# A change to a kernel

A Trainium2 kernel in raw Bass. Each change is traced through the code before it is run; then its result is given, and at the end why.

## The inputs

From the reference program:

~~~python
kernel_name = 'mk_macaron_d1_jaxref_r4_0c7779'
~~~

The reference program's inputs, by name, type and shape:

~~~text
L0_attn_x: float32 [4, 1024, 256]
L0_attn_W_dq: float32 [256, 64]
L0_attn_W_uq: float32 [64, 256]
L0_attn_W_dkv: float32 [256, 64]
L0_attn_W_uk: float32 [64, 256]
L0_attn_W_uv: float32 [64, 256]
L0_attn_W_o: float32 [256, 256]
L0_ffn_gate_weight: float32 [8, 256]
L0_ffn_gate_up_proj: float32 [8, 512, 256]
L0_ffn_down_proj: float32 [8, 256, 256]
L0_ffn_similarity_matrix: float32 [8, 8]
~~~

## The kernel

This version passes the check below. Parts that the changes do not touch are left out, as marked.

~~~python
from contextlib import ExitStack
import concourse.bass as bass
from concourse import mybir
F32 = mybir.dt.float32
F32R = mybir.dt.float32r
BF16 = mybir.dt.bfloat16
F16 = mybir.dt.float16
I32 = mybir.dt.int32
ALU = mybir.AluOpType
ACT = mybir.ActivationFunctionType
AX_X = mybir.AxisListType.X
P = 128
B, S, D = 4, 1024, 256
N = B * S
NT = N // P
DC = D // P
E = 8
EP = P // 4
F = 256
EW = 2 * F + D
# ... lines 21 to 24 left out
H, DK, DL = 16, 16, 64
HG = 4
# ... lines 27 to 33 left out
PARTS = 3
# ... lines 35 to 42 left out
ST_BANKS = 3
AHEAD = 11
READER_LATENCY = 1000
def wait(eng, sem, value):
    if not isinstance(value, int) or value > 0:
        eng.wait_ge(sem, value)
def hold(eng, sem, value, T):
    wait(eng, sem, value)
    if not isinstance(value, int):
        eng.sem_inc(T.holds_passed[eng.engine], 1)
class Chain:
    def __init__(self, eng, sem):
        self.eng, self.sem, self.n = eng, sem, 0
    def link(self, ins):
        self.n += 1
        ins.then_inc(self.sem, 1)
        self.eng.wait_ge(self.sem, self.n)
class Mem:
    def __init__(self, nc, ctx, tag):
        self.nc, self.ctx, self.tag = nc, ctx, tag
    def sb(self, name, shape, dt=F32):
        return self.ctx.enter_context(self.nc.sbuf_tensor(f"{self.tag}_{name}", shape, dt))
    def ps(self, name, shape, dt=F32):
        return self.ctx.enter_context(self.nc.psum_tensor(f"{self.tag}_{name}", shape, dt))
    def sem(self, name):
        return self.ctx.enter_context(self.nc.semaphore(f"{self.tag}_{name}"))
# ... lines 69 to 97 stand in the diff
        ln = LayerNorm(nc, T, M)
        CH = NT // U
        raw, inv = M.sb("raw", [P, 2, U, H, OW]), M.sb("inv", [P, 2, U, H])
        att = M.sb("att", [P, 2, U, H, DK])
        aT = M.sb("aT", [P, U, DC, P])
        xn = M.sb("xn", [P, 2, U, D])
        xT = M.sb("xT", [P, DC, U, P])
        lT = M.sb("lT", [P, P])
        psA, psW, psT, psL = ([M.ps(f"{n}{i}", [P, 512]) for i in range(2)] for n in ("psA", "psW", "psT", "psL"))
        xn_stored = [M.sem(f"xn_stored{b}") for b in range(2)]
        xn_ready, t_done, xT_ready, l_done, l_copied = (M.sem(n) for n in ("xn_ready", "t_done", "xT_ready", "l_done", "l_copied"))
        xn_view = xn_dram.rearrange("(n p) d -> p n d", p=P)
        attended = o_dram is not None
        if attended:
            raw_loaded = [M.sem(f"raw_loaded{b}") for b in range(2)]
            inv_ready, att_ready, at_done, aT_ready, w_done, added = (
                M.sem(n) for n in ("inv_ready", "att_ready", "at_done", "aT_ready", "w_done", "added"))
            o_view = o_dram.rearrange("(n p) w -> p n w", p=P)
        block = ctx.enter_context(nc.Block())
        def row(c, s):
            return x[:, bass.ds(c * U + s, 1), :].rearrange("p a d -> p (a d)")
        def steps(eng, step):
            def has(c):
                return lambda d: not isinstance(c, int) or 0 <= c + d < CH
            for c in range(-2, 2):
                step(c, c % 2, has(c))
            with eng.Fori(1, CH // 2 - 1) as it:
                for b in range(2):
                    step(it * 2 + b, b, has(it))
            for c in range(CH - 2, CH + 2):
                step(c, c % 2, has(c))
        @block.sync
        def _(sp):
            def load(c, b):
                sp.dma_start(raw[:, b].rearrange("p n h w -> p n (h w)"), o_view[:, bass.ds(c * U, U), :]).then_inc(raw_loaded[b], 16)
            def step(c, b, has):
                if attended and has(4):
                    hold(sp, att_ready, c * U + (2 * U + U), T)
                    load(c + 4, b)
                if has(0):
                    hold(sp, xn_ready, c * U + U, T)
# ... lines 139 to 145 stand in the diff
                loads(sp, pair)
            if attended:
                for b in range(2):
                    load(b, b)
            for c in range(-2, 2):
                step(c, c % 2, lambda d: 0 <= c + d < CH)
            with sp.Fori(1, CH // 2 - 2) as it:
                for b in range(2):
# ... lines 154 to 159 stand in the diff
        def _(pool):
            def step(c, b, has):
                if attended and has(2):
                    a = c + 2
                    hold(pool, inv_ready, a + 1, T)
                    hold(pool, at_done, c * U + U, T)
# ... lines 166 to 173 stand in the diff
            def step(c, b, has):
                if attended and has(2):
                    dve.wait_ge(raw_loaded[b], (c // 2) * 16 + 32)
                    wait(dve, att_ready, c * U + U)
                    nc.vector.reciprocal(inv[:, b], raw[:, b, :, :, DK]).then_inc(inv_ready, 1)
                if not has(0):
                    return
                for s in range(U):
                    if attended:
# ... lines 183 to 185 left out
                        if s:
                            hold(dve, added, n, T)
                            ln.tile_stats(s - 1, x[:, bass.ds(n - 1, 1), :])
                    else:
# ... lines 190 to 192 left out
                        ln.tile_stats(s, x[:, bass.ds(c * U + s, 1), :])
                if attended:
                    hold(dve, added, c * U + U, T)
                    ln.tile_stats(U - 1, x[:, bass.ds(c * U + U - 1, 1), :])
# ... lines 197 to 205 left out
        def _(pe):
# ... lines 207 to 209 left out
            def project(c, s):
                n = c * U + s
                pe.wait_ge(aT_ready, n + 1)
                wait(pe, added, n - 1)
# ... lines 214 to 216 left out
            def turn_att(c, b, s):
                n = c * U + s
                pe.wait_ge(att_ready, n + 1)
                wait(pe, aT_ready, n - 1)
# ... lines 221 to 224 left out
            def turn(c, b, s):
                n = c * U + s
                pe.wait_ge(xn_ready, n + 1)
                wait(pe, xT_ready, n - 1)
# ... lines 229 to 231 left out
            def scores(c):
                pe.wait_ge(xT_ready, c * U + U)
                for k in range(DC):
                    for s in range(U):
                        ins = nc.tensor.matmul(psL[0][s * EP:(s + 1) * EP, 0:P], T.gateT[:, k, :], xT[:, k, s, :],
                                               start=(k == 0), stop=(k == DC - 1))
                ins.then_inc(l_done, 1)
            def turn_scores(c):
                pe.wait_ge(l_copied, c * 2 + 1)
                nc.tensor.transpose(psL[1][:, 0:P], lT[:], T.ident[:]).then_inc(l_done, 1)
            def step(c, b, has):
                if has(-2):
                    scores(c - 2)
                for s in range(U):
                    if attended and has(0):
                        project(c, s)
                    if attended and has(1):
                        turn_att(c + 1, 1 - b, s)
                    if has(-1):
                        turn(c - 1, 1 - b, s)
                    if has(-2) and s == 1:
# ... lines 253 to 255 left out
        def _(act):
            def step(c, b, has):
                if has(-2):
                    act.wait_ge(l_done, c * 2 - 3)
                    nc.scalar.copy(lT[:], psL[0][:, 0:P]).then_inc(l_copied, 1)
                for s in range(U):
                    if attended and has(1):
                        n = (c + 1) * U + s
                        act.wait_ge(at_done, n + 1)
                        wait(act, w_done, n + 1 - U)
                        nc.scalar.copy(aT[:, s], psA[s % 2][:, 0:D].rearrange("p (k t) -> p k t", k=DC)).then_inc(aT_ready, 1)
                    if has(-1):
                        n = (c - 1) * U + s
                        act.wait_ge(t_done, n + 1)
                        wait(act, l_done, c * 2 - 3)
                        nc.scalar.copy(xT[:, :, s, :], psT[s % 2][:, 0:D].rearrange("p (k t) -> p k t", k=DC)).then_inc(xT_ready, 1)
                    if has(-2) and s == 1:
                        act.wait_ge(l_done, c * 2 - 2)
                        nc.scalar.copy(logits[:, bass.ds((c - 2) * U, U), :],
# ... lines 275 to 282 stand in the diff
        M = Mem(nc, ctx, tag)
        shape = [P, NT, E]
        top = [M.sb(f"top{k}", [P, NT]) for k in range(TOPK)]
        choice = [M.sb(f"choice{k}", [P, NT]) for k in range(TOPK)]
        picked = M.sb("picked", [P, TOPK, NT, E])
        work = M.sb("work", [P, NT, E])
        rest = M.sb("rest", [P, NT, E])
        gap, expgap, den = (M.sb(n, [P, NT]) for n in ("gap", "expgap", "den"))
        primary, masked, unmasked = (M.sb(n, [P, E]) for n in ("primary", "masked", "unmasked"))
        sim, simw = M.sb("sim", [P, E, E]), M.sb("simw", [P, E, E])
        best, best_j, moved, emap = (M.sb(n, [P, E]) for n in ("best", "best_j", "moved", "emap"))
        target = M.sb("target", [P, SLOTC])
        routed = M.sb("routed", [P, SLOTC, E], BF16)
        big = M.sb("big", [P, SLOTC, E])
        upto = M.sb("upto", [P, SLOTC + 1, E])
        ones = M.sb("ones", [P, SLOTC])
        zeros = M.sb("zeros", [P, MT], F16)
        counts_i, tiles_i = M.sb("counts_i", [P, E], I32), M.sb("tiles_i", [P, E], I32)
        tiles, tiles_end, row0 = (M.sb(n, [P, E]) for n in ("tiles", "tiles_end", "row0"))
        place, place_i = M.sb("place", [P, SLOTC]), M.sb("place_i", [P, SLOTC], I32)
        lane_i, tile_i = M.sb("lane_i", [P, SLOTC], I32), M.sb("tile_i", [P, SLOTC], I32)
        lane, tile = M.sb("lane", [P, SLOTC], F16), M.sb("tile", [P, SLOTC], F16)
        ended = M.sb("ended", [P, MT, E])
        expert_f = M.sb("expert_f", [P, MT])
        CW = 8
        number16 = M.sb("number16", [P, P, CW], F16)
        lane_hot = M.sb("lane_hot", [P, 2, P, CW], F16)
# ... lines 310 to 339 stand in the diff
            v = nc.vector
            c.link(v.memset(ones[:], 1.0))
            c.link(v.memset(zeros[:], 0.0))
            c.link(v.memset(upto[:, 0, :], 0.0))
            src = logits
            for k in range(TOPK):
                c.link(v.tensor_reduce(top[k][:], src[:], AX_X, ALU.max))
                c.link(v.tensor_tensor(work[:], src[:], bc(top[k][:], 2, shape), ALU.not_equal))
                c.link(v.scalar_tensor_tensor(work[:], work[:], float(E), bc(iota_e, 1, shape), ALU.mult, ALU.add))
                c.link(v.tensor_reduce(choice[k][:], work[:], AX_X, ALU.min))
                ins = v.tensor_tensor(picked[:, k], bc(iota_e, 1, shape), bc(choice[k][:], 2, shape), ALU.is_equal)
                ins.then_inc(picked_ready, 1)
                dve.wait_ge(picked_ready, k + 1)
                if k == 0:
                    c.link(v.scalar_tensor_tensor(rest[:], picked[:, 0], -BIG, logits[:], ALU.mult, ALU.add))
                    src = rest
            v.tensor_tensor(gap[:], top[1][:], top[0][:], ALU.subtract).then_inc(gap_ready, 1)
            dve.wait_ge(counted, 1)
            c.link(v.tensor_reduce(primary[:], ps_count[:, 0:NT * E].rearrange("p (n e) -> p e n", e=E), AX_X, ALU.add))
            c.link(v.tensor_scalar(primary[:], primary[:], 1.0, None, ALU.min))
            v.tensor_scalar(unmasked[:], primary[:], -1.0, 1.0, ALU.mult, ALU.add)
            c.link(v.tensor_scalar(masked[:], primary[:], BIG, -BIG, ALU.mult, ALU.add))
            ee = [P, E, E]
            dve.wait_ge(T.w_loaded, T.N_W)
            c.link(v.tensor_tensor(sim[:], T.simb[:], bc(primary[:], 1, ee), ALU.mult))
            c.link(v.tensor_tensor(sim[:], sim[:], bc(masked[:], 1, ee), ALU.add))
            c.link(v.tensor_reduce(best[:], sim[:], AX_X, ALU.max))
            c.link(v.tensor_tensor(simw[:], sim[:], bc(best[:], 2, ee), ALU.not_equal))
            c.link(v.scalar_tensor_tensor(simw[:], simw[:], float(E), bc(iota_e, 1, ee), ALU.mult, ALU.add))
            c.link(v.tensor_reduce(best_j[:], simw[:], AX_X, ALU.min))
            c.link(v.scalar_tensor_tensor(moved[:], best[:], THRESHOLD, unmasked[:], ALU.is_ge, ALU.mult))
            c.link(v.tensor_tensor(best_j[:], best_j[:], iota_e, ALU.subtract))
            c.link(v.tensor_tensor(best_j[:], best_j[:], moved[:], ALU.mult))
            c.link(v.tensor_tensor(emap[:], best_j[:], iota_e, ALU.add))
            full = [P, SLOTC, E]
            c.link(v.tensor_tensor(big[:], picked[:].rearrange("p k n e -> p (k n) e"), bc(emap[:], 1, full), ALU.mult))
            c.link(v.tensor_reduce(target[:], big[:], AX_X, ALU.add))
            v.tensor_tensor(routed[:], bc(iota_e, 1, full), bc(target[:], 2, full), ALU.is_equal).then_inc(routed_ready, 1)
            dve.wait_ge(exp_ready, 1)
# ... lines 379 to 393 left out
            c.link(v.tensor_tensor_scan(tiles_end[:], ones[:, 0:E], tiles[:], 0.0, ALU.mult, ALU.add))
            c.link(v.tensor_tensor(row0[:], tiles_end[:], tiles[:], ALU.subtract))
            c.link(v.tensor_scalar(row0[:], row0[:], float(P), None, ALU.mult))
            c.link(v.tensor_tensor(big[:], upto[:, 0:SLOTC, :], before, ALU.add))
            c.link(v.tensor_tensor(big[:], big[:], bc(row0[:], 1, full), ALU.add))
            c.link(v.tensor_tensor(big[:], big[:], routed[:], ALU.mult))
# ... lines 400 to 405 left out
            def hot(r, b):
                cols = bass.ds(r * CW, CW)
                lanes, tiles_of = [P, P, CW], [P, MT, CW]
                wait(dve, hot_used, r - 1)
                v.tensor_tensor(tile_hot[:, b], number16[:, 0:MT], bc(tile[:, cols], 1, tiles_of),
                                ALU.is_equal).then_inc(hot_ready, 1)
                v.tensor_tensor(lane_hot[:, b], number16[:], bc(lane[:, cols], 1, lanes),
                                ALU.is_equal).then_inc(hot_ready, 1)
            dve.wait_ge(exp_ready, 2)
            table_steps(dve, hot)
            te = [P, MT, E]
            c.link(v.tensor_tensor(ended[:], bc(T.iota[:, 0:MT], 2, te), bc(tiles_end[:], 1, te), ALU.is_ge))
            c.link(v.tensor_reduce(expert_f[:], ended[:], AX_X, ALU.add))
            c.link(v.tensor_scalar(R.expert[:], expert_f[0:1, :], float(E - 1), None, ALU.min))
            dve.wait_ge(table_done, 1)
            found = ps_table[:, 0:MT]
            c.link(v.scalar_tensor_tensor(empty[:], found, 0.0, T.unused_row[:], ALU.is_equal, ALU.mult))
            c.link(v.scalar_tensor_tensor(R.slot[:], found, -1.0, empty[:], ALU.add, ALU.add))
            c.link(v.tensor_scalar(R.token[:], R.slot[:], N - 1, None, ALU.bitwise_and))
        @block.gpsimd
        def _(pool):
            def by_column(r, b):
                cols = bass.ds(r * CW, CW)
                hold(pool, hot_ready, r * 2 + 1, T)
# ... lines 430 to 447 stand in the diff
                pe.wait_ge(hot_ready, r * 2 + 2)
                pe.wait_ge(col_ready, r + 1)
                pe.wait_ge(number_ready, r + 1)
                for j in range(CW):
                    for number in (tile_col, tile_lane):
                        ins = nc.tensor.matmul(ps_table[:, 0:MT], lane_hot[:, b, :, j], number[:, b, :, j], start=False, stop=False)
                ins.then_inc(hot_used, 1)
            table_steps(pe, add)
            nc.tensor.matmul(ps_table[:, 0:MT], lane_hot[:, 1, :, 0], zeros[:], start=False, stop=True).then_inc(table_done, 1)
def phase_experts(nc, T, tag, R, W, xn_dram, y_dram):
    with ExitStack() as ctx:
        M = Mem(nc, ctx, tag)
        UT = 8
        ITS = MT // UT
        RING = 4
        index, target = M.sb("index", [P, UT], I32), M.sb("target", [P, UT], I32)
        xg = M.sb("xg", [P, RING, D])
        xT = [M.sb(f"xT{part}", [P, 2, DC, P], F32R) for part in range(2)]
        hT = [M.sb(f"hT{part}", [P, 2, DC, P], F32R) for part in range(2)]
# ... lines 467 to 469 left out
        psX, psH, psG, psY = ([M.ps(f"{n}{i}", [P, 512]) for i in range(2)] for n in ("psX", "psH", "psG", "psY"))
        x_loaded, y_stored = ([M.sem(f"{n}{i}") for i in range(RING)] for n in ("x_loaded", "y_stored"))
        index_ready, xt_done, xhigh_ready, xlow_ready, gu_done, sg_ready, hid_ready, ht_done, hhigh_ready, hlow_ready, y_done, \
            y_ready = (
                M.sem(n) for n in ("index_ready", "xt_done", "xhigh_ready", "xlow_ready", "gu_done", "sg_ready", "hid_ready",
                                   "ht_done", "hhigh_ready", "hlow_ready", "y_done", "y_ready"))
        block = ctx.enter_context(nc.Block())
        def steps(body, eng):
            body(0)
            with eng.Fori(1, ITS - 1) as it:
                body(it)
            body(ITS - 1)
        def some(t):
            return not isinstance(t, int) or 0 <= t < MT
        def chunks(ps):
            return ps[:, 0:D].rearrange("p (c t) -> p c t", c=DC)
        @block.gpsimd
        def _(pool):
            def indices(it, s):
                t, cols = it * UT + s, slice(s, s + RING)
                first = isinstance(it, int) and it == 0
                hold(pool, xt_done, t + 1 - RING, T)
                nc.gpsimd.tensor_copy(index[:, cols], R.token[:, bass.ds(t, RING)]).then_inc(index_ready, 1)
# ... lines 493 to 495 left out
            def places(it, s):
                for i in range(RING):
                    hold(pool, y_stored[i], (it - 2) * (16 * UT // RING) + 16 * (s // RING) + 16, T)
                nc.gpsimd.tensor_copy(target[:, s:s + RING], R.slot[:, bass.ds(it * UT + s - UT, RING)]).then_inc(index_ready, 1)
            def gather(it, s):
                i = s % RING
                hold(pool, xt_done, it * UT + s + 1 - RING, T)
                nc.gpsimd.indirect_dma_start(xg[:, i, :], None, xn_dram,
                                             bass.IndirectOffsetOnAxis(ap=index[:, s:s + 1], axis=0)).then_inc(x_loaded[i], 16)
# ... lines 505 to 509 left out
            def body(it):
# ... lines 511 to 528 left out
        def _(pe):
            def transpose_x(it, s):
                t = it * UT + s
                pe.wait_ge(x_loaded[s % RING], it * (16 * UT // RING) + 16 * (s // RING) + 16)
                wait(pe, xlow_ready, t - 1)
# ... lines 534 to 536 left out
            def transpose_h(t, s):
                pe.wait_ge(hid_ready, t + 1)
                wait(pe, hlow_ready, t - 1)
# ... lines 540 to 548 left out
            def gate_up(t, s, e):
                pe.wait_ge(xlow_ready, t + 1)
                wait(pe, hid_ready, t - 1)
                product(psG[s % 2][:], xT, s, e, slice(0, 2 * F)).then_inc(gu_done, 1)
            def down(t, s, e):
                pe.wait_ge(hlow_ready, t + 1)
                wait(pe, y_ready, t - 1)
                product(psY[s % 2][:, 0:D], hT, s, e, slice(2 * F, EW)).then_inc(y_done, 1)
            def expert(t):
                return pe.value_load(R.expert[0:1, bass.ds(t, 1)], min_val=0, max_val=E - 1)
            def body(it):
# ... lines 560 to 579 left out
        def _(act):
            def high_x(t, s):
                act.wait_ge(xt_done, t + 1)
                wait(act, gu_done, t - 1)
                nc.scalar.copy(xT[0][:, s % 2], chunks(psX[s % 2])).then_inc(xhigh_ready, 1)
            def high_h(t, s):
                act.wait_ge(ht_done, t + 1)
                wait(act, y_done, t - 1)
                nc.scalar.copy(hT[0][:, s % 2], chunks(psH[s % 2])).then_inc(hhigh_ready, 1)
            def copy_y(it, s):
                t = it * UT + s
                act.wait_ge(y_done, t + 1)
                wait(act, y_stored[s % RING], it * (16 * UT // RING) + 16 * (s // RING))
                nc.scalar.copy(y[:, s % RING, :], psY[s % 2][:, 0:D]).then_inc(y_ready, 1)
            def body(it):
                for s in range(UT):
                    t = it * UT + s
                    act.wait_ge(gu_done, t + 1)
                    wait(act, hid_ready, t - 1)
# ... lines 599 to 612 left out
        def _(dve):
            def low_x(t, s):
                dve.wait_ge(xhigh_ready, t + 1)
                nc.vector.tensor_tensor(xT[1][:, s % 2], chunks(psX[s % 2]), xT[0][:, s % 2], ALU.subtract).then_inc(xlow_ready, 1)
            def low_h(t, s):
                dve.wait_ge(hhigh_ready, t + 1)
                nc.vector.tensor_tensor(hT[1][:, s % 2], chunks(psH[s % 2]), hT[0][:, s % 2], ALU.subtract).then_inc(hlow_ready, 1)
            def body(it):
                for s in range(UT):
                    t = it * UT + s
                    dve.wait_ge(sg_ready, t + 1)
                    wait(dve, ht_done, t - 1)
                    nc.vector.tensor_tensor(hid[:, s % 2, :], sg[:, s % 2, :], psG[s % 2][:, F:2 * F], ALU.mult).then_inc(hid_ready, 1)
# ... lines 626 to 633 left out
def phase_sum(nc, T, tag, R, x, y_dram, out):
    with ExitStack() as ctx:
        M = Mem(nc, ctx, tag)
        yk = M.sb("yk", [P, 2, TOPK, U, D])
        y_loaded = [M.sem(f"y_loaded{b}") for b in range(2)]
        first_added, added, stored = (M.sem(n) for n in ("first_added", "added", "stored"))
# ... lines 640 to 644 left out
        def _(sp):
            def load(c, b):
                for k in range(TOPK):
                    sp.dma_start(yk[:, b, k], y_view[:, k, bass.ds(c * U, U), :]).then_inc(y_loaded[b], 16)
# ... lines 649 to 663 left out
        def _(dve):
            with dve.Fori(0, CH // 2) as it:
                for b in range(2):
                    for s in range(U):
# ... lines 668 to 671 left out
                        nc.vector.scalar_tensor_tensor(row, yk[:, b, 0, s, :], R.weight[:, 0, bass.ds(n, 1)], row,
                                                       ALU.mult, ALU.add).then_inc(first_added, 1)
                    for s in range(U):
# ... lines 675 to 677 left out
                        nc.vector.scalar_tensor_tensor(row, yk[:, b, 1, s, :], R.weight[:, 1, bass.ds(n, 1)], row,
                                                       ALU.mult, ALU.add).then_inc(added, 1)
class LayerNorm:
    def __init__(self, nc, T, M):
        self.nc, self.T = nc, T
        self.stats, self.moments = M.sb("stats", [P, U, 6]), M.sb("moments", [P, U, 2])
        self.std, self.rstd = M.sb("std", [P, U]), M.sb("rstd", [P, U])
        self.stats_done, self.var_ready, self.std_ready = (M.sem(n) for n in ("stats_done", "var_ready", "std_ready"))
# ... lines 686 to 700 left out
class Stacks:
    GB = H // HG
    N_LOADS = len(Q_PARTS) + len(K_PARTS) + 1
    def __init__(self, M, qk_dram, v_dram):
        self.qk_dram, self.v_dram = qk_dram, v_dram
        self.qst = [M.sb(f"qst{s}", [P, HG, S], BF16) for s in range(SLOTS)]
        self.kst = [M.sb(f"kst{s}", [P, HG, S], BF16) for s in range(SLOTS)]
        self.v_rows = [M.sb(f"v_rows{s}", [P, QT, HG * DK]) for s in range(SLOTS)]
        self.loaded = [M.sem(f"loaded{s}") for s in range(SLOTS)]
    def load(self, sp, g, slot):
        b, hg = g // self.GB, g % self.GB
        for kind, st, which in ((0, self.qst, Q_PARTS), (1, self.kst, K_PARTS)):
            for r, part in enumerate(which):
                src = self.qk_dram[kind, part, bass.ds(hg * (HG * DK), HG * DK), bass.ds(b * S, S)]
                sp.dma_start(st[slot][r * DK:(r + 1) * DK, :, :],
                             src.rearrange("(h d) t -> d h t", d=DK)).then_inc(self.loaded[slot], 16)
        src = self.v_dram[bass.ds(b * S, S), bass.ds(hg * (HG * DK), HG * DK)]
        sp.dma_start(self.v_rows[slot][:], src.rearrange("(j p) w -> p j w", p=P)).then_inc(self.loaded[slot], 16)
def phase_qkv(nc, T, tag, R, x, y_dram, A):
    with ExitStack() as ctx:
        M = Mem(nc, ctx, tag)
        ln = LayerNorm(nc, T, M)
        W = U * P
        CH = N // W
        NU = 4
# ... lines 726 to 729 left out
        parts = M.sb("parts", [P, NU, PARTS, W], BF16)
# ... lines 731 to 736 left out
        y_loaded = [M.sem(f"y_loaded{b}") for b in range(2)]
        parts_stored = [M.sem(f"parts_stored{u}") for u in range(NU)]
        first_added, added, xn_ready, t_done, xT_ready, c_done, cT_ready, u_done, high_ready, left_ready, mid_ready, \
            low_ready, v_done, v_ready = (
                M.sem(n) for n in ("first_added", "added", "xn_ready", "t_done", "xT_ready", "c_done", "cT_ready",
                                   "u_done", "high_ready", "left_ready", "mid_ready", "low_ready", "v_done", "v_ready"))
        v_stored = [M.sem(f"v_stored{b}") for b in range(2)]
# ... lines 744 to 758 left out
        def _(sp):
            def load(c, b):
                for k in range(TOPK):
                    sp.dma_start(yk[:, b, k], y_view[:, k, bass.ds(c * U, U), :]).then_inc(y_loaded[b], 16)
            def store(c, b, more):
# ... lines 764 to 766 left out
                for u in range(NU):
                    hold(sp, low_ready, c * NU + u + 1, T)
                    rows = slice((u % 2) * P, (u % 2) * P + P)
                    sp.dma_start(qk_dram[u // 2, :, rows, bass.ds(c * W, W)].rearrange("a p t -> p a t"),
                                 parts[:, u]).then_inc(parts_stored[u], 16)
                hold(sp, v_ready, c * 2 + 2, T)
                sp.dma_start(v_view[:, bass.ds(c * U, U), :], vx[:, b]).then_inc(v_stored[b], 16)
# ... lines 774 to 789 left out
        def _(pool):
            def step(c, b, now, ahead):
                for u in range(NU if now else 0):
                    hold(pool, mid_ready, c * NU + u + 1, T)
                    nc.gpsimd.tensor_tensor(parts[:, u, 2, :], left[:, u % 2, :], parts[:, u, 1, :],
                                            ALU.subtract).then_inc(low_ready, 1)
            steps(pool, step)
        @block.vector
        def _(dve):
            def step(c, b, now, ahead):
# ... lines 800 to 803 left out
                for s in range(U):
                    if now:
                        r = c * NU + s
                        dve.wait_ge(high_ready, r + 1)
                        wait(dve, low_ready, r - 1)
                        nc.vector.tensor_tensor(left[:, s % 2, :], psU[s % 2][:], parts[:, s, 0, :], ALU.subtract).then_inc(left_ready, 1)
                    if ahead:
# ... lines 811 to 813 left out
                        nc.vector.scalar_tensor_tensor(row(a, s), yk[:, b, 0, s, :], weight[0], row(a, s),
                                                       ALU.mult, ALU.add).then_inc(first_added, 1)
# ... lines 816 to 818 left out
                        nc.vector.scalar_tensor_tensor(row(a, s), yk[:, b, 1, s, :], weight[1], row(a, s),
                                                       ALU.mult, ALU.add).then_inc(added, 1)
                if ahead:
                    stats(U - 1)
                if ahead:
                    ln.variance(dve, a)
                    ln.reciprocal(dve, a)
                    for s in range(U):
                        if s == 0:
                            wait(dve, t_done, c + 1)
# ... lines 829 to 831 left out
        def _(pe):
            def turn(c, b):
                pe.wait_ge(xn_ready, c * U + U)
                wait(pe, xT_ready, c * DC)
# ... lines 836 to 839 left out
            def latents(c, b):
                pe.wait_ge(xT_ready, c * DC + DC)
                wait(pe, cT_ready, c)
# ... lines 843 to 845 left out
            def up(c, b, u):
                pe.wait_ge(cT_ready, c + 1)
                wait(pe, left_ready, c * NU + u - 1)
# ... lines 849 to 851 left out
            def values(c, b, i):
                wait(pe, v_ready, c * 2 + i - 1)
# ... lines 854 to 876 left out
        def _(act):
            def copy_turned(c):
                act.wait_ge(t_done, c + 1)
                wait(act, c_done, c)
                for k in range(DC):
                    nc.scalar.copy(xT[:, k, :], psT[k][:]).then_inc(xT_ready, 1)
            def copy_latents(c, b):
                act.wait_ge(c_done, c + 1)
                wait(act, v_done, (c - 1) * 2)
                nc.scalar.copy(cT[:, b], psC[:]).then_inc(cT_ready, 1)
            def high(c, u):
                r = c * NU + u
                act.wait_ge(u_done, r + 1)
                wait(act, parts_stored[u], c * 16)
                nc.scalar.copy(parts[:, u, 0, :], psU[u % 2][:]).then_inc(high_ready, 1)
            def middle(c, u):
                act.wait_ge(left_ready, c * NU + u + 1)
                nc.scalar.copy(parts[:, u, 1, :], left[:, u % 2, :]).then_inc(mid_ready, 1)
            def copy_values(c, b, i):
                act.wait_ge(v_done, c * 2 + i + 1)
                wait(act, v_stored[b], (c // 2) * 16)
                nc.scalar.copy(vx[:, b, 2 * i:2 * i + 2, :], psV[i][:].rearrange("p (s d) -> p s d", s=2)).then_inc(v_ready, 1)
# ... lines 899 to 947 left out
        can = []
# ... lines 949 to 985 left out
def phase_attention(nc, T, tag, A, o_dram):
    with ExitStack() as ctx:
        M = Mem(nc, ctx, tag)
# ... lines 989 to 995 left out
        qst, kst, v_rows, loaded, N_LOADS = A.qst, A.kst, A.v_rows, A.loaded, A.N_LOADS
# ... lines 997 to 1007 left out
        o_stored = [M.sem(f"o_stored{c}") for c in range(2)]
        m_loaded, filled, drained, max_ready, m_ready, st_done, exp_done, pv_done, o_copied, pool_done, chain = (
            M.sem(n) for n in ("m_loaded", "filled", "drained", "max_ready", "m_ready", "st_done", "exp_done", "pv_done",
                               "o_copied", "pool_done", "chain"))
        RING0 = NS + 1 + AHEAD
        RING = NS + 3
# ... lines 1014 to 1040 left out
        def _(sp):
            def store_out(g):
                b, hg = g // A.GB, g % A.GB
                for c in range(2):
                    hold(sp, drained, out_at(g, c), T)
# ... lines 1046 to 1082 left out
        def _(pe):
            def score(u, slot, r, bank):
                h, i, k0, w, _ = units[u]
                wait(pe, drained, r + 1 - RING_BANKS)
                nc.tensor.matmul(psR[bank][:, 0:w], qst[slot][0:KROWS, h, i * P:(i + 1) * P],
                                 kst[slot][0:KROWS, h, k0:k0 + w], start=True, stop=True).then_inc(filled, 1)
            def turn_max(g, r, bank):
                wait(pe, drained, r + 1 - RING_BANKS)
                pe.wait_ge(max_ready, g + 1)
                nc.tensor.transpose(psR[bank][0:MROW, 0:P], maxq[:].rearrange("p h i -> p (h i)"), T.ident[:]).then_inc(filled, 1)
            def turn_out(g, c, r, bank):
                wait(pe, drained, r + 1 - RING_BANKS)
# ... lines 1095 to 1098 left out
            def score_t(g, k, j, c, h):
                n, a = n_st[j, c, h], max(c * 512, j * P)
                ps = psS[n % ST_BANKS][:, a - c * 512:512]
                wait(pe, exp_done, g * ST + n + 1 - ST_BANKS)
# ... lines 1103 to 1107 left out
            def pv(g, k, j, c):
# ... lines 1109 to 1112 left out
                if j == 0:
                    wait(pe, o_copied, g * 2 + c - 1)
# ... lines 1115 to 1119 left out
            def step(g, k, later, with_before):
                base, idx, asked = ring_base(g), 0, False
                pe.wait_ge(m_loaded, g * (16 * PARTS) + 16 * PARTS)
                for what, *at in plan_step(units, later, with_before)[0]:
# ... lines 1124 to 1130 left out
                    if what == "s":
                        u, ahead = at
                        if ahead == 2 and not asked:
                            pe.wait_ge(loaded[(k + 2) % SLOTS],
# ... lines 1135 to 1142 left out
            pe.wait_ge(loaded[0], 16 * N_LOADS)
# ... lines 1144 to 1146 left out
            pe.wait_ge(loaded[1], 16 * N_LOADS)
# ... lines 1148 to 1154 left out
        def _(act):
            def copy_out(g, c):
                act.wait_ge(pv_done, g * PV + n_pv[QHALF * (c + 1) - 1, c] + 1)
                nc.scalar.copy(oT[:, c, :], psO[c][:]).then_inc(o_copied, 1)
            def step(g, k, later, with_before):
                for (j, c), n in n_pv.items():
                    if j > 1:
                        act.wait_ge(pv_done, g * PV + n_pv[j - 2, c] + 1)
                    else:
                        wait(act, pv_done, (g - 1) * PV + n_pv[j + QHALF * (c + 1) - 2, c] + 1)
# ... lines 1165 to 1174 left out
        def _(dve):
            def link(ins, g, n):
                ins.then_inc(chain, 1)
                dve.wait_ge(chain, g * CHAIN + n)
# ... lines 1179 to 1193 left out
            def split_max(g, r, bank):
                dve.wait_ge(filled, r + 1)
                wait(dve, m_loaded, g * (16 * PARTS))
                nc.vector.tensor_scalar(neg[:], psR[bank][0:MROW, 0:P], -1.0, None, ALU.mult).then_inc(drained, 1)
                dve.wait_ge(drained, r + 1)
                link(nc.vector.tensor_copy(mparts[:, 0], neg[:]), g, 2)
                link(nc.vector.tensor_tensor(mid[:], neg[:], mparts[:, 0], ALU.subtract), g, 3)
                link(nc.vector.tensor_copy(mparts[:, 1], mid[:]), g, 4)
                nc.vector.tensor_tensor(mparts[:, 2], mid[:], mparts[:, 1], ALU.subtract).then_inc(m_ready, 1)
            def copy_rows(g, c, r, bank):
                dve.wait_ge(filled, r + 1)
                wait(dve, o_stored[c], g * 16)
                nc.vector.tensor_copy(orow[:, c], psR[bank][:].rearrange("p (x w) -> p x w", w=VW)[:, :, 0:OW]).then_inc(drained, 1)
            def step(g, k, later, with_before):
                base = ring_base(g)
                for idx, (what, at, *_) in enumerate(plan_step(units, later, with_before)[1]):
# ... lines 1210 to 1221 left out
            for u in range(AHEAD):
                row_max(u, NS + 1 + u, (NS + 1 + u) % RING_BANKS)
            steps(step)(dve)
            for c in range(2):
                copy_rows(NG - 1, c, out_at(NG - 1, c) - 1, ring_bank(NG - 1, 2 + c))
class Tables:
# ... lines 1228 to 1233 stand in the diff
    row_i, lane_i = M.sb("row_i", [P, MT], I32), M.sb("lane_i", [P, 1], I32)
    T.iota, T.eps = M.sb("iota", [P, P]), M.sb("eps", [P, 1])
    T.col_number, T.lane_number = M.sb("col_number", [P, SLOTC]), M.sb("lane_number", [P, 1])
    T.unused_row = M.sb("unused_row", [P, MT])
    made = M.sem("made")
    T.const_ready = M.sem("const_ready")
    T.N_CONST = 1
    with nc.Block() as block:
        @block.gpsimd
        def _(pool):
            g = nc.gpsimd
            c = Chain(pool, made)
            c.link(g.memset(T.ones_f[:], 1.0))
            c.link(g.memset(T.ones_bf[:], 1.0))
            c.link(g.memset(T.gateT[:], 0.0))
            c.link(g.memset(T.causal[:], 0.0))
            c.link(g.memset(T.causal_t[:], 0.0))
# ... lines 1251 to 1256 stand in the diff
                                   pattern=square, channel_multiplier=-1))
            c.link(g.affine_select(out=T.causal[:, 512 - P:], in_=T.causal[:, 512 - P:], compare_op=ALU.is_ge, fill=NEG, base=0,
                                   pattern=[[-1, P]], channel_multiplier=1))
            c.link(g.affine_select(out=T.causal_t[:], in_=T.causal_t[:], compare_op=ALU.is_ge, fill=NEG, base=0,
                                   pattern=square, channel_multiplier=-1))
            c.link(g.iota(iota_i[:], [[1, P]], base=0, channel_multiplier=0))
            c.link(g.iota(col_i[:], [[P, SLOTC]], base=0, channel_multiplier=0))
            c.link(g.iota(lane_i[:], [[0, 1]], base=1, channel_multiplier=1))
            c.link(g.iota(row_i[:], [[P, MT]], base=TOPK * N + 1, channel_multiplier=1))
            c.link(g.memset(T.eps[:], EPS))
            c.link(g.tensor_copy(T.iota[:], iota_i[:]))
# ... lines 1268 to 1270 left out
class Routing:
    def __init__(self, M, k):
        self.weight = M.sb(f"weight{k}", [P, TOPK, NT])
        self.token = M.sb(f"token{k}", [P, MT], I32)
        self.slot = M.sb(f"slot{k}", [P, MT], I32)
        self.expert = M.sb(f"expert{k}", [1, MT], I32)
def program(nc, x, W_dq, W_uq, W_dkv, W_uk, W_uv, W_o, gate, gate_up, down, similarity, out):
    with ExitStack() as ctx:
        M = Mem(nc, ctx, "all")
        T = Tables()
        xs = M.sb("x", [P, NT, D])
        logits = M.sb("logits", [P, NT, E])
        R = Routing(M, 0)
        T.gateT, T.simb = M.sb("gateT", [P, DC, EP]), M.sb("simb", [P, E, E])
        T.wdown = M.sb("wdown", [P, DC, 2 * DL])
# ... lines 1286 to 1291 stand in the diff
        y_dram = nc.dram_tensor("y_rows", (TOPK * N + MT * P, D), F32).ap()
        qk_dram = nc.dram_tensor("qk_parts", (2, PARTS, D, N), BF16).ap()
        v_dram = nc.dram_tensor("v_rows", (N, D), F32).ap()
        o_dram = nc.dram_tensor("o_rows", (N, H * OW), F32).ap()
        phase_constants(nc, T, M)
        x_view = x.rearrange("(n p) d -> p n d", p=P)
# ... lines 1298 to 1301 left out
        T.N_W = 16 * len(weights)
        assert E == NT // U and D == F and U * EP == P
        def load_x(sp, pair):
            if isinstance(pair, int) and pair == 0:
                sp.dma_start(T.gateT[:, :, 0:E], split(gate)).then_inc(T.gate_loaded, 16)
                for c in range(2):
                    n = slice(c * U, (c + 1) * U)
                    sp.dma_start(xs[:, n, :], x_view[:, n, :]).then_inc(T.x_loaded[c], 16)
                return
            hold(sp, T.x_loaded[2], (pair - 1) * 16, T)
            n = bass.ds(pair * (2 * U), 2 * U)
            sp.dma_start(xs[:, n, :], x_view[:, n, :]).then_inc(T.x_loaded[2], 16)
        def load_others(sp):
            for dst, src in weights:
# ... lines 1316 to 1322 stand in the diff
        moe("a", None, load_x, load_others)
        with ExitStack() as both:
            A = Stacks(Mem(nc, both, "stacks"), qk_dram, v_dram)
            phase_qkv(nc, T, "q", R, xs, y_dram, A)
            phase_attention(nc, T, "t", A, o_dram)
        moe("b", o_dram)
        phase_sum(nc, T, "s", R, xs, y_dram, out)
def kernel(L0_attn_x, L0_attn_W_dq, L0_attn_W_uq, L0_attn_W_dkv, L0_attn_W_uk, L0_attn_W_uv, L0_attn_W_o, L0_ffn_gate_weight,
# ... lines 1331 to 1335 left out
    arrays = {
# ... lines 1337 to 1340 left out
        "gate_up": rows(np.transpose(L0_ffn_gate_up_proj, (0, 2, 1))),
        "down": rows(np.transpose(L0_ffn_down_proj, (0, 2, 1))),
        "similarity": rows(L0_ffn_similarity_matrix).reshape(E * E),
# ... lines 1344 to 1350 left out
~~~

## The check

Each version is built for the chip and then run in the instruction-level simulator with its race detector on. The run must end, and the outputs must be finite and agree with the reference within bounds. A version can fail by a data race, a semaphore race, a deadlock, NaN or inf, wrong values, a read of memory that it has not written, or a refusal by the build. The simulator fills memory that was never written with NaN and refuses most reads of bytes that still belong to an earlier tile.

## Change 1, to the kernel above

~~~diff
--- before.py
+++ after.py
@@ -69,29 +69,34 @@
 def bc(ap, axis, shape):
     return ap.unsqueeze(axis).to_broadcast(shape)
 class Weights:
-    ROUTED = 2
-    def __init__(self, nc, T, M, gate_up, down):
-        self.nc, self.T = nc, T
+    CHUNKS = [(k, cols) for k in range(DC) for cols in (slice(0, 512), slice(512, EW))]
+    PAIR = 2
+    def __init__(self, nc, T, M, gate_up, down, layer):
+        self.nc, self.T, self.layer = nc, T, layer
         self.sources = ((slice(0, 2 * F), gate_up), (slice(2 * F, EW), down))
         self.parts = [M.sb(f"w{part}", [P, DC, E, EW], F32R) for part in range(2)]
-        self.loaded = [M.sem(f"w_loaded{b}") for b in range(2)]
-        self.high_ready, self.low_ready = M.sem("w_high"), M.sem("w_low")
-    def whole(self, e):
-        return self.parts[1][:, :, bass.ds(e, 1), :].bitcast(F32)
-    def load(self, sp, e, b):
-        hold(sp, self.loaded[b], (e // 2) * 32, self.T)
-        for cols, src in self.sources:
-            sp.dma_start(self.parts[1][:, :, bass.ds(e, 1), cols].bitcast(F32).rearrange("p c a f -> p (c a) f"),
-                         src[bass.ds(e, 1), :, :].rearrange("a (c p) f -> p (a c) f", p=P)).then_inc(self.loaded[b], 16)
-    def high(self, act, e, b):
-        act.wait_ge(self.loaded[b], (e // 2) * 32 + 32)
-        self.nc.scalar.copy(self.parts[0][:, :, bass.ds(e, 1), :], self.whole(e)).then_inc(self.high_ready, 1)
-    def low(self, pool, e):
-        hold(pool, self.high_ready, e + 1, self.T)
-        one = bass.ds(e, 1)
+        self.loaded, self.high_ready, self.low_done, self.low_ready = T.w_parts_loaded, T.w_high, T.w_low_done, T.w_low
+    def load(self, sp, pair):
+        both = slice(pair * self.PAIR, (pair + 1) * self.PAIR)
         for k in range(DC):
-            self.nc.gpsimd.tensor_tensor(self.parts[1][:, k, one, :], self.parts[1][:, k, one, :].bitcast(F32),
-                                         self.parts[0][:, k, one, :], ALU.subtract).then_inc(self.low_ready, 1)
+            for cols, src in self.sources:
+                sp.dma_start(self.parts[1][:, k, both, cols].bitcast(F32),
+                             src[both, k * P:(k + 1) * P, :].rearrange("a p f -> p a f")).then_inc(self.loaded[pair], 16)
+    def high(self, act, e):
+        act.wait_ge(self.loaded[e // self.PAIR], (self.layer + 1) * (16 * DC * len(self.sources)))
+        self.nc.scalar.copy(self.parts[0][:, :, e, :], self.parts[1][:, :, e, :].bitcast(F32)).then_inc(self.high_ready, 1)
+    def difference(self, pe, e, banks):
+        pe.wait_ge(self.high_ready, self.layer * E + e + 1)
+        for n, (k, cols) in enumerate(self.CHUNKS):
+            out = banks[n][:, 0:cols.stop - cols.start]
+            if e:
+                pe.wait_ge(self.low_ready, (self.layer * E + e - 1) * len(self.CHUNKS) + n + 1)
+            self.nc.tensor.matmul(out, self.T.ident[:], self.parts[1][:, k, e, cols].bitcast(F32), start=True, stop=False)
+            self.nc.tensor.matmul(out, self.T.minus[:], self.parts[0][:, k, e, cols], start=False, stop=True).then_inc(self.low_done, 1)
+    def low(self, act, e, banks):
+        for n, (k, cols) in enumerate(self.CHUNKS):
+            act.wait_ge(self.low_done, (self.layer * E + e + 1) * len(self.CHUNKS))
+            self.nc.scalar.copy(self.parts[1][:, k, e, cols], banks[n][:, 0:cols.stop - cols.start]).then_inc(self.low_ready, 1)
 def phase_logits(nc, T, tag, x, xn_dram, logits, W, o_dram=None, loads=None, load_others=None):
     with ExitStack() as ctx:
         M = Mem(nc, ctx, tag)
@@ -139,7 +144,6 @@
                     sp.dma_start(xn_view[:, bass.ds(c * U, U), :], xn[:, b]).then_inc(xn_stored[b], 16)
                     if loads and b == 0 and has(4):
                         loads(sp, c // 2 + 2)
-                    W.load(sp, c, b)
                     if loads and isinstance(c, int) and c == CH - 2:
                         load_others(sp)
             for pair in range(2 if loads else 0):
@@ -154,6 +158,8 @@
                     step(it * 2 + b, b, lambda d: True)
             for c in range(CH - 4, CH):
                 step(c, c % 2, lambda d: 0 <= c + d < CH)
+            for pair in range(E // W.PAIR):
+                W.load(sp, pair)
             for b in range(2):
                 sp.wait_ge(xn_stored[b], 16 * (CH // 2))
         @block.gpsimd
@@ -166,8 +172,6 @@
                     for s in range(U):
                         nc.gpsimd.tensor_tensor(att[:, b, s], raw[:, b, s, :, 0:DK], bc(inv[:, b, s, :], 2, [P, H, DK]),
                                                 ALU.mult).then_inc(att_ready, 1)
-                if has(-2) and has(W.ROUTED - 2):
-                    W.low(pool, c - 2)
             steps(pool, step)
         @block.vector
         def _(dve):
@@ -275,8 +279,6 @@
                                        psL[1][:, 0:P].rearrange("p (s e) -> p s e", s=U)[:, :, 0:E]).then_inc(l_copied, 1)
                 if has(0):
                     ln.deviation(act, c)
-                if has(-2) and has(W.ROUTED - 2):
-                    W.high(act, c - 2, b)
             steps(act, step)
 def phase_route(nc, T, tag, logits, R, W):
     with ExitStack() as ctx:
@@ -310,30 +312,37 @@
         tile_hot, tile_col, tile_lane = (M.sb(n, [P, 2, MT, CW], F16) for n in ("tile_hot", "tile_col", "tile_lane"))
         empty = M.sb("empty", [P, MT])
         ps_count, ps_before, ps_total, ps_table = (M.ps(n, [P, 512]) for n in ("ps_count", "ps_before", "ps_total", "ps_table"))
+        ps_w = [M.ps(f"ps_w{n}", [P, 512]) for n in range(len(W.CHUNKS))]
         chain_sem, gap_ready, exp_ready, picked_ready, counted, routed_ready, ranked, hot_ready, col_ready, \
             number_ready, hot_used, table_done = (
                 M.sem(n) for n in ("chain", "gap_ready", "exp_ready", "picked_ready", "counted", "routed_ready", "ranked",
                                    "hot_ready", "col_ready", "number_ready", "hot_used", "table_done"))
         block = ctx.enter_context(nc.Block())
         iota_e = T.iota[:, 0:E]
-        def table_steps(eng, body):
+        def table_steps(eng, body, between=None):
             for b in range(2):
                 body(b, b)
+            if between:
+                between()
             with eng.Fori(1, SLOTC // CW // 2) as it:
                 for b in range(2):
                     body(it * 2 + b, b)
         @block.scalar
         def _(act):
-            for e in range(E - W.ROUTED, E):
-                W.high(act, e, e % 2)
-            act.wait_ge(gap_ready, 1)
-            nc.scalar.activation(expgap[:], gap[:], ACT.Exp).then_inc(exp_ready, 1)
-            nc.scalar.copy(number16[:], bc(T.iota[:], 2, [P, P, CW])).then_inc(exp_ready, 1)
+            for e in range(E):
+                W.high(act, e)
+                if e:
+                    W.low(act, e - 1, ps_w)
+                if e == 3:
+                    act.wait_ge(gap_ready, 1)
+                    nc.scalar.activation(expgap[:], gap[:], ACT.Exp).then_inc(exp_ready, 1)
+                if e == 5:
+                    nc.scalar.copy(number16[:], bc(T.iota[:], 2, [P, P, CW])).then_inc(exp_ready, 1)
             def by_lane(r, b):
                 act.wait_ge(hot_ready, r * 2 + 1)
                 wait(act, hot_used, r - 1)
                 nc.scalar.activation(tile_lane[:, b], tile_hot[:, b], ACT.Copy, scale=T.lane_number[:]).then_inc(number_ready, 1)
-            table_steps(act, by_lane)
+            table_steps(act, by_lane, lambda: W.low(act, E - 1, ps_w))
         @block.vector
         def _(dve):
             c = Chain(dve, chain_sem)
@@ -430,18 +439,22 @@
                 hold(pool, hot_used, r - 1, T)
                 nc.gpsimd.tensor_tensor(tile_col[:, b], tile_hot[:, b], bc(T.col_number[:, cols], 1, [P, MT, CW]),
                                         ALU.mult).then_inc(col_ready, 1)
-            for e in range(E - W.ROUTED, E):
-                W.low(pool, e)
             table_steps(pool, by_column)
         @block.tensor
         def _(pe):
+            for e in range(2):
+                W.difference(pe, e, ps_w)
             pe.wait_ge(picked_ready, 1)
             nc.tensor.matmul(ps_count[:, 0:NT * E], T.ones_f[:], picked[:, 0].rearrange("p n e -> p (n e)"),
                              start=True, stop=True).then_inc(counted, 1)
+            for e in range(2, 5):
+                W.difference(pe, e, ps_w)
             pe.wait_ge(routed_ready, 1)
             rhs = routed[:].rearrange("p c e -> p (c e)")
             nc.tensor.matmul(ps_before[:], T.lower_bf[:], rhs, start=True, stop=True)
             nc.tensor.matmul(ps_total[:], T.ones_bf[:], rhs, start=True, stop=True).then_inc(ranked, 1)
+            for e in range(5, E):
+                W.difference(pe, e, ps_w)
             pe.wait_ge(hot_ready, 2)
             nc.tensor.matmul(ps_table[:, 0:MT], lane_hot[:, 0, :, 0], zeros[:], start=True, stop=False)
             def add(r, b):
@@ -1228,6 +1241,7 @@
     pass
 def phase_constants(nc, T, M):
     T.ident, T.ident_bf = M.sb("ident", [P, P]), M.sb("ident_bf", [P, P], BF16)
+    T.minus = M.sb("minus", [P, P], F32R)
     T.causal, T.causal_t = M.sb("causal", [P, 512]), M.sb("causal_t", [P, P], BF16)
     T.lower_bf, T.ones_bf, T.ones_f = M.sb("lower_bf", [P, P], BF16), M.sb("ones_bf", [P, P], BF16), M.sb("ones_f", [P, P])
     iota_i, col_i = M.sb("iota_i", [P, P], I32), M.sb("col_i", [P, SLOTC], I32)
@@ -1251,6 +1265,7 @@
             square = [[1, P]]
             c.link(g.affine_select(out=T.ident[:], in_=T.ones_f[:], compare_op=ALU.is_equal, fill=0.0, base=0,
                                    pattern=square, channel_multiplier=-1))
+            c.link(g.tensor_scalar(T.minus[:], T.ident[:], -1.0, None, ALU.mult))
             c.link(g.affine_select(out=T.ident_bf[:], in_=T.ones_bf[:], compare_op=ALU.is_equal, fill=0.0, base=0,
                                    pattern=square, channel_multiplier=-1))
             c.link(g.affine_select(out=T.lower_bf[:], in_=T.ones_bf[:], compare_op=ALU.is_gt, fill=0.0, base=0,
@@ -1286,6 +1301,8 @@
         T.wup, T.wuv = M.sb("wup", [P, D]), M.sb("wuv", [P, D])
         T.wo = M.sb("wo", [P, DC, D])
         T.w_loaded, T.gate_loaded = M.sem("w_loaded"), M.sem("gate_loaded")
+        T.w_parts_loaded = [M.sem(f"w_parts_loaded{pair}") for pair in range(E // Weights.PAIR)]
+        T.w_high, T.w_low_done, T.w_low = M.sem("w_high"), M.sem("w_low_done"), M.sem("w_low")
         T.x_loaded = [M.sem(f"x_loaded{i}") for i in range(3)]
         T.holds_passed = {e.engine: M.sem(n) for e, n in ((nc.gpsimd, "pool_holds"), (nc.sync, "sp_holds"), (nc.vector, "dve_holds"))}
         xn_dram = nc.dram_tensor("xn_rows", (N, D), F32).ap()
@@ -1316,7 +1333,7 @@
                 sp.dma_start(dst, src).then_inc(T.w_loaded, 16)
         def moe(tag, o_rows, *loads):
             with ExitStack() as layer:
-                W = Weights(nc, T, Mem(nc, layer, tag), gate_up, down)
+                W = Weights(nc, T, Mem(nc, layer, tag), gate_up, down, "ab".index(tag))
                 phase_logits(nc, T, tag + "l", xs, xn_dram, logits, W, o_rows, *loads)
                 phase_route(nc, T, tag + "r", logits, R, W)
                 phase_experts(nc, T, tag + "e", R, W, xn_dram, y_dram)
~~~

### Trace

1. The hunks, in order.
   - `Weights`: `CHUNKS` and `PAIR` replace `ROUTED`. `load` works by expert pairs, `high` by expert. `difference` on TensorE writes PSUM, and `low` on ScalarE copies it into `parts[1]`. Semaphores come from `T`.
   - `phase_logits`: the per-step `W.load`, `W.low` and `W.high` go. Four pair loads are issued on sync after the steps.
   - `phase_route`: `ps_w`, four PSUM tensors, is added. `table_steps` gains `between`. The ScalarE stream becomes a loop over eight experts, the pool lows go, and the PE stream takes eight `difference` calls in groups 0-1, 2-4 and 5-7.
   - `phase_constants`: `T.minus`, [128,128] F32R, is made by GpSimd.
   - `program`: four `w_parts_loaded`, `w_high`, `w_low_done` and `w_low`. `moe` passes `"ab".index(tag)`, 0 or 1.

2. Shapes of the loads. DC = 2, E = 8, F = 256, EW = 768. For pair 0, k 0, the destination `parts[1][:, 0, 0:2, 0:512]` is [128, 2, 512], and the source `src[0:2, 0:128, :]` rearranged is [128, 2, 512]. For `down` both sides are [128, 2, 256]. The last pair takes experts 6 and 7. Rows `k * P:(k + 1) * P` match the old `(c p)` split. Partitions stay in dim 0 and the last dim is contiguous. All 2 x 8 x 768 columns are covered.

3. Can a ScalarE wait pass on part of the data? Each `loaded[pair]` gets DC * 2 = 4 DMAs of 16, or 64 per layer. `high` waits `(layer + 1) * 64`: 64 in layer a, 128 in layer b. Four DMAs share one semaphore, and the Trainium skill (DMA: Bandwidth & Descriptors) warns that intermediate values say nothing. Here the wait is for the sum of every increment issued so far, so it needs all four. Layer b's loads are issued only after layer a's phases, in which both experts of each pair waited for 64. No mixing.

4. Loads may be in flight when the logits block ends. Their destination lives in the `layer` ExitStack, which outlasts `phase_route`, and their semaphores now live in `program`. The only consumers, `high` in route and what follows it, wait on the full count. `load_others` already crosses the same edge with `T.w_loaded`, awaited in route by `dve.wait_ge(T.w_loaded, T.N_W)`. The removed `hold` also took its `sem_inc` on `holds_passed`; no printed line waits on that semaphore.

5. Do removed steps strand a wait? Apart from the `sem_inc` on `holds_passed` inside `hold`, the old `high` and `low` raised only `high_ready` and `low_ready`. `l_done`, `l_copied`, `xn_ready`, `inv_ready` and `att_ready` keep their producers. No printed wait in the expert phase names the weight semaphores; its lines that pick the weights are partly left out. Its data dependency on route crosses the same block boundary as `R.token` and `R.expert`.

6. Expert 0 by hand, layer a. ScalarE: `high(0)` waits 64, copies into `parts[0]`, `high_ready` = 1. PE: `difference(0)` waits for 1 and runs four chunk pairs, `low_done` 1 to 4. ScalarE: `high(1)`, then `low(0)` waits `low_done >= 4` and copies four banks, `low_ready` 1 to 4. `difference(1)` waits `high_ready >= 2`, then for chunk n `low_ready >= n + 1`. Expert 7: PE waits `high_ready >= 8` and `low_ready >= 24 + n + 1`, that is 25 to 28, produced by `low(6)`; `low(7)` waits 32. Layer b, expert 0: `high_ready >= 9`, `low_done >= 36`; its lows raise `low_ready` from 32 to 36, and expert 1 waits 33 to 36. The values fit.

7. Can PE overwrite a bank while ScalarE reads it? Chunk n of expert e+1 goes to bank n only after `low_ready` counts the copy of chunk n of expert e. PE may be writing bank 0 for e+1 while ScalarE copies bank 1, but those are different banks. ScalarE starts `low(e)` only after all four groups of e finish. Increments sit on the producing matmul or copy, so they fire on completion. No collision.

8. SBUF hazards. `low(e)` overwrites what `high(e)` and the fp32 matmul read. `high(e)` completed before `high_ready` let PE start, and the matmuls completed before `low_done` reached the awaited count. `high(e)` precedes `low(e-1)`, but they touch different expert columns. PE's read of DMA-written bytes follows the ScalarE wait through `high_ready`. All ordered, including the reads made under the F32 view.

9. Is there a cycle? ScalarE order: h0, h1 l0, h2 l1, h3 l2, exp, h4 l3, h5 l4, number16, h6 l5, h7 l6, two `by_lane`, l7, loop.
   - `l2` needs `difference(2)`, behind `picked_ready >= 1`. DVE raises that from `logits` and constants alone, so it arrives.
   - exp needs `gap_ready`, raised by DVE before its `counted` wait.
   - `difference(3)` and `(4)` need l2, h3, l3 and h4, all before h5 l4. No routing result is needed by ScalarE here.
   - `l5` needs `difference(5)`, behind `routed_ready`. DVE needs `counted` and `w_loaded` for it, and waits `exp_ready >= 1` only after raising it. `counted` comes after `difference(1)`, which needs h1 and l0 only.
   - DVE waits `exp_ready >= 2`: number16 follows l4, and PE did `difference(4)` before waiting for `routed_ready`. It closes.
   
10. The tail. `difference(7)` needs h7 and l6, both before `by_lane`. PE then waits `hot_ready >= 2`, raised by `hot(0)`, whose `hot_used` wait is -1 and skipped. `by_lane(0)` needs `hot_ready >= 1` and `by_lane(1)` needs 3; `hot(1)` waits 0, also skipped. Then `low(7)` waits 32, already reached. In the loop r = 2 needs `hot_used >= 1`, given by `add(0)` once `number_ready`, `col_ready` and `hot_ready` are there; none needs l7. The last trip follows the same pattern. No deadlock.

11. PSUM space. Route had four [P, 512] fp32 tensors, four banks. `CHUNKS` has four entries, so `ps_w` takes four more: 8 of 8, exactly full. No other PSUM allocation is printed in that phase. Chunk widths 512 and 256 fit one bank each, as the Trainium skill (PSUM) demands.

12. Operands. First matmul: `T.ident` F32 with an F32 view. Second: `T.minus` F32R with `parts[0]` F32R. Types match within each. `start=True` clears the bank's bits, then `start=False` adds; each group has its bank alone and groups do not interleave within it. Output is `ident.T @ w` minus `high`, the old subtraction in fp32 apart from possible tiny matmul rounding in w, well below the low part's purpose. ScalarE may read PSUM and write SBUF, and its F32R output matches that of `high`.

13. `T.minus`. `c.link(affine_select(... T.ident ...))` waits for completion before the GpSimd `tensor_scalar`, both in SBUF. -1.0 and 0 are exact. The constants block precedes PE's first read. The extra link advances `c.n` itself; the closing lines of that block are left out, and `T.N_CONST = 1` does not count links.

14. Growth: 512 bytes of SBUF per partition and a net few semaphores, small. The class-level comprehension uses only module globals `DC` and `EW`, so it evaluates.

15. No fault follows. The riskiest new access is PE rewriting a `ps_w` bank while ScalarE drains it; `pe.wait_ge(self.low_ready, (self.layer * E + e - 1) * len(self.CHUNKS) + n + 1)` closes it. Residual risk lies in the full PSUM and in a builder rule for the fp32/F32R pair. The forecast is a pass.

Verdict before the run: it passes the check (chance of passing: 80 in 100).

### Result

The version passed the check. It also gave the right result on a Trainium2 chip.

## Why change 1 passed

A near version failed with a semaphore race:

~~~text
SemaphoreRace: Activation (I-796) waits for semaphore $110 a_w_loaded0 >= 32, which can be met by SP (I-148) (incremented it to 16), SP (I-149) (incremented it to 32) and also by SP (I-160) (incremented it to 112), SP (I-161) (incremented it to 128): on hardware the wait may pass after either.
~~~

From that version to this one (the hunks that bear on the fault; one other is left out):

~~~diff
--- before.py
+++ after.py
@@ -71,27 +71,30 @@
 class Weights:
     CHUNKS = [(k, cols) for k in range(DC) for cols in (slice(0, 512), slice(512, EW))]
-    def __init__(self, nc, T, M, gate_up, down):
-        self.nc, self.T = nc, T
+    PAIR = 2
+    def __init__(self, nc, T, M, gate_up, down, layer):
+        self.nc, self.T, self.layer = nc, T, layer
         self.sources = ((slice(0, 2 * F), gate_up), (slice(2 * F, EW), down))
         self.parts = [M.sb(f"w{part}", [P, DC, E, EW], F32R) for part in range(2)]
-        self.loaded = [M.sem(f"w_loaded{b}") for b in range(2)]
-        self.high_ready, self.low_done, self.low_ready = M.sem("w_high"), M.sem("w_low_done"), M.sem("w_low")
-    def load(self, sp, e):
-        for cols, src in self.sources:
-            sp.dma_start(self.parts[1][:, :, e, cols].bitcast(F32),
-                         src[e].rearrange("(c p) f -> p c f", p=P)).then_inc(self.loaded[e % 2], 16)
+        self.loaded, self.high_ready, self.low_done, self.low_ready = T.w_parts_loaded, T.w_high, T.w_low_done, T.w_low
+    def load(self, sp, pair):
+        both = slice(pair * self.PAIR, (pair + 1) * self.PAIR)
+        for k in range(DC):
+            for cols, src in self.sources:
+                sp.dma_start(self.parts[1][:, k, both, cols].bitcast(F32),
+                             src[both, k * P:(k + 1) * P, :].rearrange("a p f -> p a f")).then_inc(self.loaded[pair], 16)
     def high(self, act, e):
-        act.wait_ge(self.loaded[e % 2], (e // 2) * 32 + 32)
+        act.wait_ge(self.loaded[e // self.PAIR], (self.layer + 1) * (16 * DC * len(self.sources)))
         self.nc.scalar.copy(self.parts[0][:, :, e, :], self.parts[1][:, :, e, :].bitcast(F32)).then_inc(self.high_ready, 1)
     def difference(self, pe, e, banks):
-        pe.wait_ge(self.high_ready, e + 1)
+        pe.wait_ge(self.high_ready, self.layer * E + e + 1)
         for n, (k, cols) in enumerate(self.CHUNKS):
             out = banks[n][:, 0:cols.stop - cols.start]
-            wait(pe, self.low_ready, (e - 1) * len(self.CHUNKS) + n + 1)
+            if e:
+                pe.wait_ge(self.low_ready, (self.layer * E + e - 1) * len(self.CHUNKS) + n + 1)
             self.nc.tensor.matmul(out, self.T.ident[:], self.parts[1][:, k, e, cols].bitcast(F32), start=True, stop=False)
             self.nc.tensor.matmul(out, self.T.minus[:], self.parts[0][:, k, e, cols], start=False, stop=True).then_inc(self.low_done, 1)
     def low(self, act, e, banks):
         for n, (k, cols) in enumerate(self.CHUNKS):
-            act.wait_ge(self.low_done, (e + 1) * len(self.CHUNKS))
+            act.wait_ge(self.low_done, (self.layer * E + e + 1) * len(self.CHUNKS))
             self.nc.scalar.copy(self.parts[1][:, k, e, cols], banks[n][:, 0:cols.stop - cols.start]).then_inc(self.low_ready, 1)
 def phase_logits(nc, T, tag, x, xn_dram, logits, W, o_dram=None, loads=None, load_others=None):
@@ -156,6 +159,6 @@
             for c in range(CH - 4, CH):
                 step(c, c % 2, lambda d: 0 <= c + d < CH)
-            for e in range(E):
-                W.load(sp, e)
+            for pair in range(E // W.PAIR):
+                W.load(sp, pair)
             for b in range(2):
                 sp.wait_ge(xn_stored[b], 16 * (CH // 2))
@@ -1299,4 +1302,6 @@
         T.wo = M.sb("wo", [P, DC, D])
         T.w_loaded, T.gate_loaded = M.sem("w_loaded"), M.sem("gate_loaded")
+        T.w_parts_loaded = [M.sem(f"w_parts_loaded{pair}") for pair in range(E // Weights.PAIR)]
+        T.w_high, T.w_low_done, T.w_low = M.sem("w_high"), M.sem("w_low_done"), M.sem("w_low")
         T.x_loaded = [M.sem(f"x_loaded{i}") for i in range(3)]
         T.holds_passed = {e.engine: M.sem(n) for e, n in ((nc.gpsimd, "pool_holds"), (nc.sync, "sp_holds"), (nc.vector, "dve_holds"))}
~~~

The easiest thing to break is the wait on weight DMAs in flight together. The sync queue now issues all four pairs without waiting. Each `self.loaded[pair]` receives DC * 2 = 4 DMAs of 16, so 64 per layer, and `high` waits for `(self.layer + 1) * (16 * DC * len(self.sources))`: 64, then 128. That is the sum of every increment issued so far on that semaphore, so no subset can meet it. Layer b's loads follow layer a's waits.

The near version kept two semaphores, `self.loaded[e % 2]`. Experts 0, 2, 4 and 6 put 8 DMAs on `a_w_loaded0`, 128 in total, while expert 0 waited for 32. The message says so: the wait `>= 32` can be met by I-148 and I-149, and also by I-160 and I-161, which take it to 112 and 128. Those last two are likely expert 6's two loads.

The rule is in the message and in the Trainium skill's DMA page: DMAs in flight on one semaphore, with nothing ordering their increments, can fill each other's count, so only their full sum proves the data landed. The kernel before change 1 used the same two semaphores, protected by `hold(sp, self.loaded[b], (e // 2) * 32, self.T)` before each load.

The new bank traffic is closed by the `low_ready` wait in `difference` and the `low_done` wait in `low`.

The trace in hindsight. The forecast was right. Step 3 decided it: four DMAs share a semaphore, but the wait is for all 64, or 128 in layer b. Steps 6, 7, 9 and 11 close the counts, the banks, the cycle and the eight PSUM banks.

Step 10 is false in "`low(7)` waits 32, already reached": nothing before `low(7)` on ScalarE makes PE finish `difference(7)`. The wait is sure to be met later, because that difference needs only h7 and l6.

Step 5 touched expert-phase lines partly left out, and step 13 block-closing lines left out. The result settles step 15's doubts: the build accepted full PSUM and the fp32/F32R pair of matmuls, and the chip gave the right result.

To carry over. When the wait that paced DMAs on a shared semaphore is removed, add up, for each wait, every increment on it that is ordered neither after the wait nor after the increments that the wait counts, and check that the wait asks for the whole sum, earlier layers included where the semaphore outlives them.
